# A change to a kernel

A Trainium2 kernel in raw Bass. Each change is traced through the code before it is run; then its result is given, and at the end why.

## The inputs

From the reference program:

~~~python
kernel_name = 'mk_decoder_postln_d1_seqx_r4_be1f2b'
~~~

The reference program's inputs, by name, type and shape:

~~~text
x: float32 [16, 128, 256]
ctx_1024: float32 [16, 128, 256]
L0_attn_Wq: float32 [256, 256]
L0_attn_bq: float32 [256]
L0_attn_Wk: float32 [256, 256]
L0_attn_bk: float32 [256]
L0_attn_Wv: float32 [256, 256]
L0_attn_bv: float32 [256]
L0_attn_Wo: float32 [256, 256]
L0_attn_bo: float32 [256]
L0_attn_ln_g: float32 [256]
L0_attn_ln_b: float32 [256]
L0_xattn_Wq: float32 [256, 256]
L0_xattn_bq: float32 [256]
L0_xattn_Wk: float32 [256, 256]
L0_xattn_bk: float32 [256]
L0_xattn_Wv: float32 [256, 256]
L0_xattn_bv: float32 [256]
L0_xattn_Wo: float32 [256, 256]
L0_xattn_bo: float32 [256]
L0_ffn_wg1: float32 [256, 64]
L0_ffn_bg1: float32 [64]
L0_ffn_wg2: float32 [64, 8]
L0_ffn_w_in: float32 [8, 256, 512]
L0_ffn_w_out: float32 [8, 512, 256]
~~~

## The kernel

This version passes the check below. Parts that the changes do not touch are left out, as marked.

~~~python
from contextlib import ExitStack
import numpy as np
import concourse.bass as bass
from concourse import mybir
f32 = mybir.dt.float32
f16 = mybir.dt.float16
bf16 = mybir.dt.bfloat16
ACT = mybir.ActivationFunctionType
ALU = mybir.AluOpType
AX = mybir.AxisListType
NB, S, D = 16, 128, 256
NH, DH = 16, 16
NE, HID, G = 8, 512, 64
P = 128
KC = D // P
HC = HID // P
WSCALE = 256.0
PSCALE = 64.0
EPS = 1e-5
GT = 2
EARLY = 10
EDGE = (0, EARLY, 14, NB)
NG = len(EDGE) - 1
HALVES = 2
TW = HALVES * P
UNITS = (2 * NB * S + NE * (P - 1)) // P
SMALL = NE + (UNITS - NE) % 2
BIG = (UNITS - SMALL) // HALVES
MAXT = BIG + SMALL
FULL = -(-(2 * S * EARLY - NE * (TW - 1)) // TW)
MID = -(-(2 * S * NB - NE * (TW - 1)) // TW)
NX = 7
AHEAD = MAXT - BIG
CAP = NB * S + TW
RW = D + 6
RB, RG, RI = D, D + 2, D + 4
SPARE = MAXT * TW
CQV, CK, CK2, CV2, NHL = 0, 512, 768, 1024, 1280
FO, FQ2, FO2, NFL = 0, 256, 512, 768
SO, SK2, SO2 = 768, 1280, 1792
RQV, RO, RV2, RO2, NROW = 0, 512, 768, 1024, 1280
VK, VK2, VQ2, VG, VB, NVEC = 0, 2, 4, 6, 8, 10
def decoder_layer(nc, x, ctx, wpack, rows, vecs, wg1, bg1, wg2, w_in, w_out, out):
    bkt = nc.dram_tensor("bkt", (NE * CAP + TW, RW), f32).ap()
    parts = nc.dram_tensor("parts", (SPARE + 2 * NB * S, D), f32).ap()
    es = ExitStack()
    with es:
        def sb(name, shape, dt=f32):
            return es.enter_context(nc.sbuf_tensor(name, shape, dt))
        def pair(name, shape, dt=f32):
            return [sb(f"{name}{i}", shape, dt) for i in range(2)]
        def sem(name):
            return es.enter_context(nc.semaphore(name))
        ident = sb("ident", [P, P])
        identb = sb("identb", [P, P], bf16)
        blockmask = sb("blockmask", [P, P])
        mask2 = sb("mask2", [P, 2])
        bq2m = sb("bq2m", [P, 2, KC])
        pick = sb("pick", [P, 4, P], bf16)
        onesq = sb("onesq", [P, 2, 32])
        mean = sb("mean", [P, P])
        neghalf = sb("neghalf", [P, NB])
        rowb = sb("rowb", [P, NROW])
        vec = sb("vec", [P, NVEC])
        bv2 = sb("bv2", [P, KC])
        weights = sb("weights", [P, 4096])
        wh = weights[:, 0:KC * NHL // 2].bitcast(f16).rearrange("p (k n) -> p k n", k=KC)
        wl = weights[:, KC * NHL // 2:KC * NHL].bitcast(f16).rearrange("p (k n) -> p k n", k=KC)
        wf = weights[:, KC * NHL:KC * (NHL + NFL)].rearrange("p (k n) -> p k n", k=KC)
        scratch = sb("scratch", [P, 4096])
        stage = scratch[:, 0:KC * NHL].rearrange("p (k n) -> p k n", k=KC)
        XC = pair("XC", [P, 2 * KC, P])
        XCTh = pair("XCTh", [P, 2 * KC, P], f16)
        XCTl = pair("XCTl", [P, 2 * KC, P], f16)
        XB = pair("XB", [P, D])
        QV = pair("QV", [P, 2 * D])
        qmax = pair("qmax", [P, NH])
        QS = pair("QS", [P, D])
        QE = pair("QE", [P, D])
        qsum = pair("qsum", [P, NH])
        qrec = pair("qrec", [P, NH])
        kmax = pair("kmax", [P, KC])
        knb = pair("knb", [P, KC])
        KE = pair("KE", [P, KC, P])
        ksum = pair("ksum", [P, KC])
        krec = pair("krec", [P, KC])
        QKT = pair("QKT", [P, 2 * KC, P])
        ST = pair("ST", [P, KC, P])
        OT = pair("OT", [P, KC, P])
        bst = [pair(f"bst{n}_", [P, 6]) for n in range(3)]
        mv = [pair(f"mv{n}_", [P, 2]) for n in range(3)]
        veps = [pair(f"veps{n}_", [P, 1]) for n in range(3)]
        rstd = [pair(f"rstd{n}_", [P, 1]) for n in range(3)]
        R = pair("R", [P, 2, D])
        R1, R2 = ([r[:, k, :] for r in R] for k in range(2))
        X1 = pair("X1", [P, D])
# ... lines 97 to 99 left out
        QM = pair("QM", [P, KC, 2, P])
        QMb = [t[:].bitcast(bf16)[:, :, :, 1:2 * P:2] for t in QM]
        K2b = [t[:].bitcast(bf16)[:, :, 1:2 * P:2] for t in K2]
        NM = pair("NM", [P, 4, 32], bf16)
        MT = pair("MT", [P, P], bf16)
        EW = sb("EW", [P, NE, 2, 2048], f16)
        LS = pair("LS", [P, KC, P])
        RS = pair("RS", [P, KC, P])
        NT = pair("NT", [P, 2, KC, P])
        O2T = [t[:, 0, :, :] for t in NT]
        REC = sb("REC", [P, NB, RW])
        X2T = pair("X2T", [P, KC, P])
        rows_all = sb("rows_all", [P, NB, D])
        EX = [rows_all[:, 8 * p:8 * p + 8, :].rearrange("q b d -> q (b d)")
              .rearrange("q (u j t) -> q u j t", u=4, j=4) for p in range(2)]
        TX = [rows_all[:].rearrange("p b d -> p (b d)")[:, HALVES * RW * k:HALVES * RW * (k + 1)]
              .rearrange("p (f w) -> p f w", f=HALVES) for k in range(NX)]
        XR = [scratch[:, EARLY * P + D * k:EARLY * P + D * (k + 1)] for k in range(3)] + [sb("XR3", [P, D])[:]]
# ... lines 118 to 122 left out
        GG = scratch[:, 0:EARLY // 2 * P].rearrange("g (m t) -> g m t", t=P)
        L = sb("L", [P, NB, NE])
        LE = sb("LE", [P, NB, NE])
# ... lines 126 to 130 left out
        LG = sb("LG", [P, EARLY, NE])
        PLC = sb("PLC", [P, EARLY + 1, NE])
# ... lines 133 to 141 left out
        before = sb("before", [P, P], f16)
# ... lines 143 to 158 left out
        origin = sb("origin", [P, NE + 1])
        at_row = sb("at_row", [P, NB, NE])
        spick = sb("spick", [P, 2, NB, NE])
        dest_f = sb("dest_f", [P, 2, NB])
        dest = sb("dest", [P, 2, NB], mybir.dt.int32)
        pad = sb("pad", [P, NE], mybir.dt.int32)
        spot = HALVES * RW * NX
        free = rows_all[:].rearrange("p b d -> p (b d)")[:, spot:]
        passed = free[:, 0:MAXT * (NE + 1)].rearrange("p (t e) -> p t e", e=NE + 1)
        gate = free[:, 216:216 + 4 * MAXT].rearrange("p (t v f) -> p t v f", v=2, f=HALVES)
        home = free[:, 312:312 + 2 * MAXT].bitcast(mybir.dt.int32).rearrange("p (t f) -> p t f", f=HALVES)
        passed0 = sb("passed0", [P, FULL, NE + 1])
        texp_f = sb("texp_f", [P, MAXT])
        down_f = sb("down_f", [P, MAXT])
        base_f = sb("base_f", [P, MAXT])
        texp = sb("texp", [P, MAXT], mybir.dt.int32)
        base = sb("base", [P, MAXT], mybir.dt.int32)
        mine = sb("mine", [P, HALVES, 2])
        picked = sb("picked", [P, 2, HALVES, 2])
        EW_v = EW[:].rearrange("q e l (p n) -> q e l p n", p=2)
        PT = [EW[:, 2 * k:2 * k + 2, :, :].rearrange("q e l n -> q (e l n)").bitcast(f32)
              .rearrange("q (b d) -> q b d", b=NB) for k in range(2)]
        EWF = [scratch[:, 2048 + 1024 * p:3072 + 1024 * p] for p in range(2)]
        TXh = [t[:].bitcast(f16).rearrange("p (c t) -> p c t", c=KC) for t in (QS[0], QS[1])]
        TXl = [t[:].bitcast(f16).rearrange("p (c t) -> p c t", c=KC) for t in (XB[0], XB[1])]
        HF = [scratch[:, 1024 * k:1024 * k + 1024].rearrange("p (h t) -> p h t", h=HC) for k in range(2)]
        HH = [t[:].bitcast(f16).rearrange("p (h t) -> p h t", h=HC) for t in QV]
        HL = [t[:].rearrange("p k d -> p (k d)").bitcast(f16).rearrange("p (h t) -> p h t", h=HC) for t in R]
        Y = [t[:].rearrange("p c t -> p (c t)").rearrange("p (f d) -> p f d", f=HALVES) for t in QKT]
        fst = sb("fst", [P, NB, 6])
        fmv = sb("fmv", [P, NB, 2])
        fnm = sb("fnm", [P, NB])
        fve = sb("fve", [P, NB])
        frs = sb("frs", [P, NB])
        bank = [es.enter_context(nc.psum_tensor(f"bank{i}", [P, 512], f32)) for i in range(8)]
        def chunks(t, n, w=P):
            return t[:, 0:n * w].rearrange("p (c w) -> p c w", c=n)
        s_w_ld = [sem(f"s_w_ld{q}") for q in range(3)]
        s_wo_ld, s_wo2_ld = sem("s_wo_ld"), sem("s_wo2_ld")
        s_rows_ld, s_vec_ld, s_g_ld, s_bv2_ld = sem("s_rows_ld"), sem("s_vec_ld"), sem("s_g_ld"), sem("s_bv2_ld")
        s_bo_ld, s_bo2_ld = sem("s_bo_ld"), sem("s_bo2_ld")
        s_cst, s_cstb = sem("s_cst"), sem("s_cstb")
        s_prep = sem("s_prep")
        s_bo_ps, s_bo_fold, s_bo2_ps, s_bo2_fold = sem("s_bo_ps"), sem("s_bo_fold"), sem("s_bo2_ps"), sem("s_bo2_fold")
        s_wo_fold, s_mean_ps, s_wo_mid = sem("s_wo_fold"), sem("s_mean_ps"), sem("s_wo_mid")
        s_wsp_h, s_wsp_l = sem("s_wsp_h"), sem("s_wsp_l")
        s_xld = [sem(f"s_xld{p}") for p in range(2)]
        s_cld = [sem(f"s_cld{p}") for p in range(2)]
        s_xcT, s_xcTh, s_xcTl, s_xb = sem("s_xcT"), sem("s_xcTh"), sem("s_xcTl"), sem("s_xb")
        s_qv_ps, s_k_ps, s_qv_sb, s_qmax = sem("s_qv_ps"), sem("s_k_ps"), sem("s_qv_sb"), sem("s_qmax")
        s_qs, s_qe, s_qsum, s_qrec, s_qn = sem("s_qs"), sem("s_qe"), sem("s_qsum"), sem("s_qrec"), sem("s_qn")
        s_km, s_knb, s_ke, s_krec = sem("s_km"), sem("s_knb"), sem("s_ke"), sem("s_krec")
        s_qk_ps, s_qkT, s_st_ps, s_st = sem("s_qk_ps"), sem("s_qkT"), sem("s_st_ps"), sem("s_st")
        s_o_ps, s_oT, s_ao_ps = sem("s_o_ps"), sem("s_oT"), sem("s_ao_ps")
        s_bs = [sem(f"s_bs{n}") for n in range(3)]
        s_mv = [sem(f"s_mv{n}") for n in range(3)]
        s_ve = [sem(f"s_ve{n}") for n in range(3)]
        s_rs = [sem(f"s_rs{n}") for n in range(3)]
        s_r1, s_x1, s_x1b, s_x1T, s_x1sb = sem("s_r1"), sem("s_x1"), sem("s_x1b"), sem("s_x1T"), sem("s_x1sb")
        s_kv_ps, s_k2, s_v2 = sem("s_kv_ps"), sem("s_k2"), sem("s_v2")
        s_q2_ps, s_qm0, s_qm1 = sem("s_q2_ps"), sem("s_qm0"), sem("s_qm1")
        s_nat, s_mx, s_mT_ps, s_mT = sem("s_nat"), sem("s_mx"), sem("s_mT_ps"), sem("s_mT")
        s_sc, s_ex, s_pv = sem("s_sc"), sem("s_ex"), sem("s_pv")
        s_ln, s_rec, s_nt, s_two, s_o2T = sem("s_ln"), sem("s_rec"), sem("s_nt"), sem("s_two"), sem("s_o2T")
        s_ao2, s_r2, s_x2, s_x2T, s_x2sb = sem("s_ao2"), sem("s_r2"), sem("s_x2"), sem("s_x2T"), sem("s_x2sb")
        s_gg, s_l_ps = sem("s_gg"), sem("s_l_ps")
        s_gh, s_gcp = sem("s_gh"), sem("s_gcp")
        s_ewld = [sem(f"s_ewld{q}") for q in range(2)]
        s_sel, s_cnt_ps, s_spare = sem("s_sel"), sem("s_cnt_ps"), sem("s_spare")
        s_lcp, s_pcp = sem("s_lcp"), sem("s_pcp")
        s_off, s_gap, s_le, s_second = sem("s_off"), sem("s_gap"), sem("s_le"), sem("s_second")
        s_rec_ok, s_dest, s_home = sem("s_rec_ok"), sem("s_dest"), sem("s_home")
        s_scat = [sem(f"s_scat{g}") for g in range(NG)]
        s_pad, s_padded = sem("s_pad"), sem("s_padded")
        s_tld = [sem(f"s_tld{k}") for k in range(NX)]
        s_tT, s_tTh, s_tTl = sem("s_tT"), sem("s_tTh"), sem("s_tTl")
        s_y, s_tables = sem("s_y"), sem("s_tables")
        s_yld = [sem(f"s_yld{g}") for g in range(NB // GT)]
        s_blank = sem("s_blank")
        s_ewh, s_ewl, s_up, s_hf = sem("s_ewh"), sem("s_ewl"), sem("s_up"), sem("s_hf")
        s_hh, s_hl, s_dn = sem("s_hh"), sem("s_hl"), sem("s_dn")
        s_put = [[sem(f"s_put{k}{f}") for f in range(HALVES)] for k in range(2)]
        s_fst, s_fve, s_frs = sem("s_fst"), sem("s_fve"), sem("s_frs")
        s_fy, s_outs = sem("s_fy"), sem("s_outs")
        s_fadd, s_fnm = sem("s_fadd"), sem("s_fnm")
        B_XC, B_QV, B_KK, B_QK, B_ST, B_O, B_S0, B_AO, B_X1, B_KV = 4, 0, 7, 0, 1, 3, 4, 6, 3, 2
        B_Q2, B_Q2B, B_MT, B_PV, B_AO2, B_X2, B_GH, B_BO2, B_FOLD = 5, 0, 5, 7, 1, 0, 6, 5, 6
        NAT_BANK, SC_BANK = (0, 7, 6, 5), (2, 1, 4, 3)
        LGP = [bank[(7, 5, 5)[g]][:, 0:(EDGE[g + 1] - EDGE[g]) * NE] for g in range(NG)]
        PLP = [bank[(6, 4, 4)[g]][:, 256:256 + (EDGE[g + 1] - EDGE[g] + 1) * NE] for g in range(NG)]
        def group(b):
            return sum(b >= e for e in EDGE[1:NG])
        def halves(t):
            return HALVES if t < BIG else 1
        def upto(t):
            return HALVES * min(t, BIG) + max(t - BIG, 0)
        def put_of(r, f):
            return len(range(r, MAXT if f == 0 else BIG, 2))
        def past(row, back):
            return not isinstance(row, int) or row >= back
        def split3(pe, dst, a_h, a_l, b_h, b_l, n=KC):
            for c in range(n):
                for i, (a, b) in enumerate(((a_h, b_h), (a_h, b_l), (a_l, b_h))):
                    last = pe.matmul(dst, a(c), b(c), start=(c == 0 and i == 0), stop=(c == n - 1 and i == 2))
            return last
        def one(word, emit):
            step, b = word.split(":")
            emit(step, int(b), int(b) % 2, int(b) // 2)
        def pipeline(head, order, emit, tail):
            steps = [(word[:-2], int(word[-1])) for word in order.split()]
            for word in head.split():
                one(word, emit)
            for i in range(3, NB - 1):
                for step, lag in steps:
                    if 0 <= i - lag < NB + 2 * (step in ("weights", "ewh", "ewl")):
                        emit(step, i - lag, (i - lag) % 2, (i - lag) // 2)
            for word in tail.split():
                one(word, emit)
        block = es.enter_context(nc.Block())
        @block.sync
        def _(sp):
            sp.dma_start(vec[:], vecs).then_inc(s_vec_ld, 16)
            sp.dma_start(stage[:, :, 0:512], wpack[:, :, 0:512]).then_inc(s_w_ld[0], 16)
            def load(half, p):
                sp.dma_start(XC[p][:, 0:KC, :].rearrange("p k d -> p (k d)"), x_v[half, p]).then_inc(s_xld[p], 16)
                sp.dma_start(XC[p][:, KC:2 * KC, :].rearrange("p k d -> p (k d)"), ctx_v[half, p]).then_inc(s_cld[p], 16)
            load(0, 0)
            sp.dma_start(stage[:, :, CK:CK + D], wpack[:, :, CK:CK + D]).then_inc(s_w_ld[1], 16)
            sp.dma_start(rowb[:, RQV:RQV + 2 * D], rows[RQV:RQV + 2 * D].partition_broadcast(P)).then_inc(s_rows_ld, 16)
            load(0, 1)
            sp.dma_start(wf[:, :, FO:FO + 2 * D], wpack[:, :, SO:SO + 2 * D]).then_inc(s_wo_ld, 16)
            sp.dma_start(rowb[:, RO:RO + D], rows[RO:RO + D].partition_broadcast(P)).then_inc(s_bo_ld, 16)
            sp.dma_start(stage[:, :, CK2:CK2 + 2 * D], wpack[:, :, SK2:SK2 + 2 * D]).then_inc(s_w_ld[2], 16)
            sp.dma_start(wf[:, :, FO2:FO2 + D], wpack[:, :, SO2:SO2 + D]).then_inc(s_wo2_ld, 16)
            sp.dma_start(bv2[:], rows[RV2:RV2 + D].rearrange("(k p) -> p k", p=P), allow_slow_non_contiguous=True).then_inc(s_bv2_ld, 16)
            sp.dma_start(rowb[:, RO2:RO2 + D], rows[RO2:RO2 + D].partition_broadcast(P)).then_inc(s_bo2_ld, 16)
            sp.dma_start(wg1_f[:], wg1).then_inc(s_g_ld, 16)
            sp.wait_ge(s_blank, 5)
            for q in range(2):
                sp.dma_start(bg1_c[G * q:G * q + G, :], bg1).then_inc(s_g_ld, 16)
                sp.dma_start(wg2_f[G * q:G * q + G, NE * q:NE * q + NE], wg2).then_inc(s_g_ld, 16)
            def rows_of(first, f=HALVES):
                return bkt[first, :].rearrange("(p f) w -> p f w", f=f)
            blanks = blank[:].unsqueeze(1).to_broadcast([P, HALVES, RW])
            sp.dma_start(rows_of(slice(NE * CAP, NE * CAP + TW)), blanks).then_inc(s_spare, 16)
            def emit(step, b, p, half):
                if step == "load" and past(b, 2):
                    sp.wait_ge(s_xcT, b - 1)
                    sp.wait_ge(s_xb, b - 1)
                    load(half, p)
                if step == "weights" and b >= 2:
                    if b >= 4:
                        sp.wait_ge(s_ewl, b - 3)
                    else:
                        sp.wait_ge(s_wsp_l, KC * 3)
                    sp.dma_start(EWF[p].rearrange("p (k n) -> p k n", k=(KC, HC)[p]), (w_in, w_out)[p][half - 1])\
                      .then_inc(s_ewld[p], 16)
            pipeline("load:2 weights:2",
                     "load/0 weights/0", emit, "load:15 weights:15 weights:16 weights:17")
            def tile_load(t):
                if t >= NX:
                    sp.wait_ge(s_y, upto(t - NX + 1))
                if t == BIG:
                    sp.wait_ge(s_tables, 4)
                n = halves(t)
                first = sp.value_load(base[0:1, t:t + 1], min_val=0, max_val=NE * CAP)
                sp.dma_start(TX[t % NX][:, 0:n, :], rows_of(bass.ds(first, n * P), n)).then_inc(s_tld[t % NX], 16)
            sp.wait_ge(s_spare, 16)
            sp.wait_ge(s_pv, 4 * NB)
            sp.wait_ge(s_tables, 1)
            sp.wait_ge(s_scat[0], 16 * 2 * EARLY)
            for t in range(FULL):
                tile_load(t)
            sp.wait_ge(s_tables, 2)
            for g in range(1, NG):
                sp.wait_ge(s_scat[g], 16 * 2 * (EDGE[g + 1] - EDGE[g]))
            for t in range(FULL, NX):
                tile_load(t)
            sp.wait_ge(s_pad, 1)
            for e in range(NE):
                behind = sp.value_load(pad[0:1, e:e + 1], min_val=0, max_val=NE * CAP - TW)
                sp.dma_start(bkt[bass.ds(behind, P), :], blank[:]).then_inc(s_padded, 16)
            for t in range(NX, MID):
                tile_load(t)
            sp.wait_ge(s_padded, 16 * NE)
            sp.wait_ge(s_tables, 3)
            for t in range(MID, MAXT):
                tile_load(t)
            for f in range(HALVES):
                for r in range(2):
                    sp.wait_ge(s_put[r][f], 16 * put_of(r, f))
            for g in range(NB // GT):
                sp.dma_start(PT[0][:, GT * g:GT * g + GT, :],
                             parts[SPARE:SPARE + NB * S].rearrange("(s b) d -> s b d", b=NB)[:, GT * g:GT * g + GT, :])\
                  .then_inc(s_yld[g], 16)
            for g in range(NB // GT):
                sp.wait_ge(s_fy, GT * (g + 1))
                sp.dma_start(out.rearrange("b p d -> (b p) d").rearrange("(s b) d -> s b d", b=NB)[:, GT * g:GT * g + GT, :],
                             rows_all[:, GT * g:GT * g + GT, :]).then_inc(s_outs, 16)
            sp.wait_ge(s_outs, 16 * (NB // GT))
        @block.gpsimd
        def _(pool):
            pool.memset(ident[:], 0.0).then_inc(s_cst, 1)
            pool.memset(identb[:], 0.0).then_inc(s_cst, 1)
            pool.memset(blockmask[:], 1.0).then_inc(s_cst, 1)
            pool.memset(pick[:], 0.0).then_inc(s_cst, 1)
            pool.memset(neghalf[:], -0.5).then_inc(s_cst, 1)
            pool.memset(mean[:], 1.0 / D).then_inc(s_cst, 1)
            pool.memset(onesq[:], 0.0).then_inc(s_cst, 1)
            for p in range(2):
                pool.memset(NM[p][:], 0.0).then_inc(s_cst, 1)
                pool.memset(V2[p][:], 0.0).then_inc(s_cst, 1)
            pool.wait_ge(s_cst, 11)
            for t in (ident, identb):
                pool.affine_select(out=t[:], in_=t[:], compare_op=ALU.not_equal, fill=1.0, base=0,
                                   pattern=[[-1, P]], channel_multiplier=1).then_inc(s_cstb, 1)
            bm = blockmask[:].rearrange("p (g d) -> p g d", g=8)
            pool.affine_select(out=bm, in_=bm, compare_op=ALU.is_ge, fill=0.0, base=0,
                               pattern=[[-DH, 8], [0, DH]], channel_multiplier=1).then_inc(s_cstb, 1)
            for q in range(2):
                pool.memset(onesq[:, q, DH * q:DH * q + DH], 1.0).then_inc(s_cstb, 1)
            pool.wait_ge(s_cstb, 5)
            pool.affine_select(out=bm, in_=bm, compare_op=ALU.is_ge, fill=0.0, base=DH - 1,
                               pattern=[[DH, 8], [0, DH]], channel_multiplier=-1).then_inc(s_cstb, 1)
            for q in range(4):
                pool.affine_select(out=pick[:], in_=pick[:], compare_op=ALU.not_equal, fill=1.0, base=-32 * q,
                                   pattern=[[-1, 4], [0, P]], channel_multiplier=1).then_inc(s_cstb, 1)
                pool.wait_ge(s_cstb, 7 + q)
            pool.memset(lower[:], 1.0).then_inc(s_cst, 1)
            pool.memset(before[:], 1.0).then_inc(s_cst, 1)
            pool.memset(ones[:], 1.0).then_inc(s_cst, 1)
            pool.memset(origin[:], float(NE * CAP)).then_inc(s_cst, 1)
            pool.memset(wg2_f[:], 0.0).then_inc(s_blank, 1)
            pool.memset(selh[:], 0.0).then_inc(s_blank, 1)
            pool.memset(blank[:, 0:RB], 0.0).then_inc(s_blank, 1)
            pool.memset(blank[:, RG:RW], 0.0).then_inc(s_blank, 1)
            pool.memset(blank[:, RB:RG], -1.0).then_inc(s_blank, 1)
            pool.iota(along_i[:], [[1, 32]], base=0, channel_multiplier=0).then_inc(s_cst, 1)
            pool.iota(ids_i[:], [[P, NB], [NB * S, 2]], base=SPARE, channel_multiplier=1).then_inc(s_cst, 1)
            pool.iota(spare_i[:], [[TW, MAXT], [P, HALVES]], base=0, channel_multiplier=1).then_inc(s_cst, 1)
            pool.wait_ge(s_cst, 18)
            pool.affine_select(out=before[:], in_=before[:], compare_op=ALU.is_ge, fill=0.0, base=-1,
                               pattern=[[1, P]], channel_multiplier=-1).then_inc(s_cstb, 1)
            pool.affine_select(out=lower[:], in_=lower[:], compare_op=ALU.is_ge, fill=0.0, base=-1,
                               pattern=[[1, NE], [-1, NE]], channel_multiplier=0).then_inc(s_cstb, 1)
            def power(n, p, b):
                pool.wait_ge(s_ve[n], b + 1)
                pool.tensor_tensor(rstd[n][p][:], veps[n][p][:], neghalf[:, 0:1], ALU.pow).then_inc(s_rs[n], 1)
            def norm(n, p, b, src, dst, signal):
                power(n, p, b)
                pool.wait_ge(s_cstb, 6)
                pool.wait_ge(s_rs[n], b + 1)
                pool.tensor_scalar(dst, src, mv[n][p][:, 0:1], rstd[n][p][:], ALU.subtract, ALU.mult).then_inc(signal, 1)
            def scatter(n):
                b, k = n // 2, n % 2
                pool.wait_ge(s_rec_ok, group(b) + 1)
                pool.wait_ge(s_dest, group(b) + 1)
                pool.nop(nofuse=True)
                pool.indirect_dma_start(bkt, bass.IndirectOffsetOnAxis(ap=dest[:, k, b:b + 1], axis=0), REC[:, b, :], None)\
                    .then_inc(s_scat[group(b)], 16)
            def emit(step, b, p, half):
                if step == "qs":
                    pool.wait_ge(s_qmax, b + 1)
                    if past(b, 2):
                        pool.wait_ge(s_qe, b - 1)
                    pool.tensor_tensor(QS[p][:].rearrange("p (h d) -> p h d", h=NH),
                                       QV[p][:, 0:D].rearrange("p (h d) -> p h d", h=NH),
                                       qmax[p][:].unsqueeze(2).to_broadcast([P, NH, DH]),
                                       ALU.subtract).then_inc(s_qs, 1)
                if step == "qn":
                    pool.wait_ge(s_qrec, b + 1)
                    pool.tensor_tensor(QE[p][:].rearrange("p (h d) -> p h d", h=NH),
                                       QE[p][:].rearrange("p (h d) -> p h d", h=NH),
                                       qrec[p][:].unsqueeze(2).to_broadcast([P, NH, DH]),
                                       ALU.mult).then_inc(s_qn, 1)
                if step == "xb":
                    pool.wait_ge(s_bo_fold, 1)
                    pool.wait_ge(s_xld[p], 8 * b + 16 - 8 * p)
                    if past(b, 2):
                        pool.wait_ge(s_r1, b - 1)
                    pool.tensor_tensor(XB[p][:], XC[p][:, 0:KC, :].rearrange("p k d -> p (k d)"), rowb[:, RO:RO + D], ALU.add)\
                        .then_inc(s_xb, 1)
                if step == "pw0":
                    if past(b, 2):
                        pool.wait_ge(s_r1, b - 1)
                    power(0, p, b)
                if step == "n1":
                    if past(b, 2):
                        pool.wait_ge(s_x1T, b - 1)
                        pool.wait_ge(s_x1b, b - 1)
                    norm(1, p, b, R1[p], X1[p][:], s_x1)
                if step == "x1b":
                    pool.wait_ge(s_bo2_fold, 1)
                    if past(b, 4):
                        pool.wait_ge(s_r2, b - 3)
                    if b == 0:
                        pool.wait_ge(s_wsp_l, 3 * KC)
                    pool.wait_ge(s_x1, b + 1)
                    pool.tensor_tensor(XR[b % 4], X1[p][:], rowb[:, RO2:RO2 + D], ALU.add)\
                        .then_inc(s_x1b, 1)
                if step == "nr":
                    pool.wait_ge(s_cstb, 6)
                    pool.wait_ge(s_nt, b + 1)
                    pool.tensor_scalar(NT[p][:, 1, :, :], NT[p][:, 1, :, :], -1.0, 2.0, ALU.mult, ALU.add).then_inc(s_two, 1)
                    pool.wait_ge(s_two, b + 1)
                    pool.tensor_tensor(O2T[p], O2T[p], NT[p][:, 1, :, :], ALU.mult).then_inc(s_o2T, 1)
                if step in ("pw1", "pw2"):
                    power(int(step[-1]), p, b)
                if step == "n2":
                    norm(2, p, b, R2[p], REC[:, b, 0:D], s_x2)
                if step == "sc":
                    scatter(b)
            pipeline("qs:0 xb:0 qn:0 qs:1 xb:1 qn:1 pw0:0 n1:0 qs:2 xb:2 x1b:0",
                     "pw0/2 qn/1 n1/2 xb/0 x1b/2 n2/5 nr/4 qs/0", emit,
                     "pw0:13 qn:14 n1:13 xb:15 x1b:13 n2:10 nr:11 qs:15 "
                     "pw0:14 qn:15 n1:14 x1b:14 n2:11 nr:12 pw0:15 "
                     "pw1:15 sc:0 sc:1 sc:2 sc:3 x1b:15 sc:4 sc:5 pw2:12 sc:6 sc:7 sc:8 sc:9 sc:10 sc:11 pw2:13 sc:12 sc:13 sc:14 sc:15 sc:16 "
                     "pw2:14 sc:17 sc:18 sc:19 pw2:15 "
                     "sc:20 sc:21 sc:22 sc:23 sc:24 sc:25 sc:26 sc:27 sc:28 sc:29 sc:30 sc:31")
            def put(t):
                pool.wait_ge(s_home, t + 1)
                for f in range(halves(t)):
                    pool.wait_ge(s_y, upto(t) + f + 1)
                    pool.nop(nofuse=True)
                    pool.indirect_dma_start(parts, bass.IndirectOffsetOnAxis(ap=home[:, t, f:f + 1], axis=0),
                                            Y[t % 2][:, f, :], None).then_inc(s_put[t % 2][f], 16)
            for t in range(MAXT):
                put(t)
            def sum_of_choices(g):
                rows = slice(GT * g, GT * g + GT)
                pool.wait_ge(s_yld[g], 32)
                pool.tensor_tensor(rows_all[:, rows, :], PT[0][:, rows, :], PT[1][:, rows, :], ALU.add).then_inc(s_fadd, 1)
# ... lines 491 to 497 left out
        def _(act):
            act.preload_act_table_set("natural_log_exp_and_others")
            def weights_high(q):
                cols = (slice(0, 512), slice(512, 768), slice(768, 1280))[q]
                act.wait_ge(s_w_ld[q], 16)
                act.activation(wh[:, :, cols], stage[:, :, cols], ACT.Copy, scale=PSCALE).then_inc(s_wsp_h, 1)
            weights_high(0)
            def gate_hidden(lo, hi):
                at = lo % EARLY // 2
                pairs = GG[:, at:at + (hi - lo) // 2, :]
                act.wait_ge(s_gcp, hi // 2)
                act.wait_ge(s_g_ld, 80)
                act.activation(pairs, pairs, ACT.Gelu,
                               bias=bg1_c[:], scale=2.0).then_inc(s_gg, 1)
            def copy(dst, src, signal, scale=1.0):
                act.activation(dst, src, ACT.Copy, scale=scale).then_inc(signal, 1)
            def tile_high(t):
                act.wait_ge(s_tT, t + 1)
                if t >= 2:
                    act.wait_ge(s_up, t - 1)
                n = halves(t) * P
                copy(TXh[t % 2][:, :, 0:n], chunks(bank[7 - t % 2], KC, n), s_tTh)
            def emit(step, b, p, half):
# ... lines 521 to 604 left out
                if step == "gelu":
                    gate_hidden(EDGE[b], EDGE[b + 1])
                if step == "back":
                    act.preload_act_table_set("natural_log_exp_and_others")
                if step == "exps":
                    act.wait_ge(s_off, b + 1)
                    rows = slice(EDGE[b], EDGE[b + 1])
                    act.activation(LE[:, rows, :], L[:, rows, :], ACT.Exp).then_inc(s_le, 1)
                if step == "second":
                    act.wait_ge(s_gap, b + 1)
                    rows = slice(EDGE[b], EDGE[b + 1])
                    act.activation(second[:, rows], gap[:, rows], ACT.Exp).then_inc(s_second, 1)
                if step == "lcp":
# ... lines 618 to 629 left out
                if step == "gcp" and b % 2:
                    act.wait_ge(s_gh, half + 1)
                    if b >= EARLY:
                        act.wait_ge(s_l_ps, 1)
                    copy(GG[:, half % (EARLY // 2), :], bank[B_GH][:, 0:P], s_gcp)
                if step == "ewh" and b >= 2:
                    act.wait_ge(s_ewld[p], 8 * b - 8 * p)
# ... lines 637 to 649 left out
            def hidden(t):
                act.wait_ge(s_up, t + 1)
                if t >= 2:
                    act.wait_ge(s_hl, upto(t - 1))
                    act.wait_ge(s_dn, t - 1)
                n = halves(t)
                hc = HC // n
                for g in range(n):
                    for dst, signal in ((HF, s_hf), (HH, s_hh)):
                        act.activation(dst[t % 2][:, hc * g:hc * g + hc, 0:n * P], chunks(bank[2 * (t % 2) + g], hc, n * P),
                                       ACT.Gelu, scale=2.0 / WSCALE).then_inc(signal, 1)
# ... lines 661 to 681 left out
        def _(dve):
            chain = [0]
            def small(op):
                chain[0] += 1
                op.then_inc(s_prep, 1)
                dve.wait_ge(s_prep, chain[0])
            def weights_low(q):
                dve.wait_ge(s_wsp_h, q + 1)
                cols = (slice(0, 512), slice(512, 768), slice(768, 1280))[q]
                for c in range(KC):
                    dve.scalar_tensor_tensor(wl[:, c, cols], stage[:, c, cols], PSCALE, wh[:, c, cols],
                                             ALU.mult, ALU.subtract).then_inc(s_wsp_l, 1)
            weights_low(0)
            def bo_fold():
                dve.wait_ge(s_bo_ld, 16)
                dve.wait_ge(s_bo_ps, 1)
                dve.tensor_tensor(rowb[:, RO:RO + D], bank[B_AO][:, 0:D], rowb[:, RO:RO + D], ALU.add)\
                   .then_inc(s_bo_fold, 1)
            def wo_middle():
                dve.wait_ge(s_mean_ps, 1)
                for c in range(KC):
                    dve.tensor_tensor(wf[:, c, FO:FO + D], wf[:, c, FO:FO + D], bank[B_AO][:, D:2 * D], ALU.subtract)\
                       .then_inc(s_wo_mid, 1)
            def masks():
                dve.wait_ge(s_cstb, 6)
                small(dve.tensor_reduce(mask2[:], blockmask[:, 0:P:DH].rearrange("p (a q) -> p q a", q=2), AX.X, ALU.add))
                for q in range(2):
                    small(dve.tensor_scalar(bq2m[:, q, :], vec[:, VQ2:VQ2 + KC], mask2[:, q:q + 1], None, ALU.mult))
            def constants():
                dve.wait_ge(s_cstb, 12)
                small(dve.tensor_copy(along[:], along_i[:]))
                small(dve.tensor_scalar(steps[:], along[:], float(TW), None, ALU.mult))
                small(dve.tensor_scalar(ecap[:], along[:, 0:NE], float(CAP), None, ALU.mult))
                small(dve.tensor_scalar(down8[:], along[:, 0:NE], -1.0, float(NE), ALU.mult, ALU.add))
                small(dve.tensor_copy(spare_f[:], spare_i[:]))
                small(dve.tensor_copy(REC[:, :, RI:RI + 2], ids_i[:]))
            def stats(n, p, b, src):
                if past(b, 2):
                    dve.wait_ge((s_rs[0], s_x1, s_x2)[n], b - 1)
                dve.bn_stats(bst[n][p][:], src).then_inc(s_bs[n], 1)
                dve.wait_ge(s_cstb, 6)
                dve.wait_ge(s_bs[n], b + 1)
                dve.bn_aggr(mv[n][p][:], bst[n][p][:]).then_inc(s_mv[n], 1)
                dve.wait_ge(s_mv[n], b + 1)
                grow = (1.0, 1.0, 4.0)[n]
                dve.tensor_scalar(veps[n][p][:], mv[n][p][:, 1:2], grow, grow * EPS, ALU.mult, ALU.add).then_inc(s_ve[n], 1)
            groups = [slice(EDGE[g], EDGE[g + 1]) for g in range(NG)]
            def wide(t):
                return t.unsqueeze(2).to_broadcast([P, t.shape[1], NE])
            def choice(g, k):
                rows = groups[g]
                n = rows.stop - rows.start
# ... lines 734 to 739 left out
                left = logits if k == 0 else rest[:, rows, :]
                mark = REC[:, rows, RB + k]
                small(dve.tensor_reduce(highest[:, k, rows], left, AX.X, ALU.max))
                small(dve.tensor_tensor(score[:, rows, :], left, wide(highest[:, k, rows]), ALU.is_equal))
# ... lines 744 to 753 left out
            def first_gate(g):
                rows = groups[g]
                dve.wait_ge(s_le, g + 1)
                small(dve.tensor_reduce(lsum[:, rows], LE[:, rows, :], AX.X, ALU.add))
                small(dve.reciprocal(lrec[:, rows], lsum[:, rows]))
                small(dve.tensor_scalar(REC[:, rows, RG], lrec[:, rows], 1.0 / WSCALE, None, ALU.mult))
            def second_gate(g):
                rows = groups[g]
                dve.wait_ge(s_second, g + 1)
                dve.tensor_tensor(REC[:, rows, RG + 1], second[:, rows], REC[:, rows, RG], ALU.mult).then_inc(s_rec_ok, 1)
            def destinations(g):
                rows = groups[g]
# ... lines 766 to 775 left out
                small(dve.tensor_reduce(dest_f[:, :, rows], spick[:, :, rows, :], AX.X, ALU.add))
                dve.tensor_copy(dest[:, :, rows], dest_f[:, :, rows]).then_inc(s_dest, 1)
                if g == NG - 1:
                    small(dve.tensor_copy(total[:], place[:, n, :]))
                    dve.tensor_tensor(pad[:], total[:], ecap[:], ALU.add).then_inc(s_pad, 1)
            def over_steps(sizes, first, op):
                small(dve.tensor_tensor(over[:], sizes.unsqueeze(2).to_broadcast([P, NE, NE]),
                                        steps[:, first:first + NE].unsqueeze(1).to_broadcast([P, NE, NE]), op))
                small(dve.tensor_reduce(ntile[:], over[:], AX.X, ALU.add))
            def starts(first):
                small(dve.tensor_tensor(ahead[:], lower[:], ntile[:].unsqueeze(1).to_broadcast([P, NE, NE]), ALU.mult))
                small(dve.tensor_reduce(start[:], ahead[:], AX.X, ALU.add))
                if first:
                    small(dve.tensor_scalar(start[:], start[:], float(first), None, ALU.add))
            def tables_experts(lo, hi, n, hit):
                small(dve.tensor_tensor(end[:], start[:], ntile[:], ALU.add))
                small(dve.tensor_tensor(hit[:, :, 0:NE], end[:].unsqueeze(1).to_broadcast([P, n, NE]),
                                        along[:, lo:hi].unsqueeze(2).to_broadcast([P, n, NE]), ALU.is_le))
                small(dve.tensor_reduce(texp_f[:, lo:hi], hit[:, :, 0:NE], AX.X, ALU.add))
                small(dve.tensor_scalar(down_f[:, lo:hi], texp_f[:, lo:hi], -1.0, float(NE), ALU.mult, ALU.add))
                small(dve.tensor_scalar(texp[:, lo:hi], texp_f[:, lo:hi], float(NE - 1), None, ALU.min))
            def tables(lo, hi, part=None):
                n = hi - lo
                hit = passed[:, lo:hi, :] if lo else passed0[:]
# ... lines 800 to 812 left out
                small(dve.scalar_tensor_tensor(base_f[:, lo:hi], along[:, lo:hi], float(rows), base_f[:, lo:hi],
                                               ALU.mult, ALU.add))
                dve.tensor_scalar(base[:, lo:hi], base_f[:, lo:hi], float(NE * CAP), None, ALU.min).then_inc(s_tables, 1)
            def full_tiles(part):
                if part == 0:
                    over_steps(PLC[:, EARLY, :], 1, ALU.is_ge)
                    starts(0)
                    return
                if part == 1:
                    tables(0, FULL)
                    return
                small(dve.tensor_scalar(room[:], start[:], -1.0, float(FULL), ALU.mult, ALU.add))
                small(dve.tensor_scalar(room[:], room[:], 0.0, None, ALU.max))
                small(dve.tensor_tensor(used[:], room[:], ntile[:], ALU.min))
            def whole_tiles(part):
                if part == 0:
                    over_steps(total[:], 1, ALU.is_ge)
                    small(dve.tensor_tensor(ntile[:], ntile[:], used[:], ALU.subtract))
                    starts(FULL)
                if part == 1:
                    tables(FULL, MID, 0)
                if part == 2:
                    tables(FULL, MID, 1)
            def big_tiles(part):
                if part == 0:
                    small(dve.tensor_scalar(room[:], start[:], -1.0, float(MID), ALU.mult, ALU.add))
                    small(dve.tensor_scalar(room[:], room[:], 0.0, None, ALU.max))
                    small(dve.tensor_tensor(room[:], room[:], ntile[:], ALU.min))
                    small(dve.tensor_tensor(used[:], used[:], room[:], ALU.add))
                    over_steps(total[:], 0, ALU.is_gt)
                if part == 1:
                    small(dve.tensor_copy(odd[:], ntile[:]))
                    small(dve.tensor_scalar(total[:], total[:], float(P), None, ALU.subtract))
                    over_steps(total[:], 0, ALU.is_gt)
                    small(dve.tensor_tensor(odd[:], odd[:], ntile[:], ALU.add))
                    small(dve.tensor_tensor(ntile[:], ntile[:], used[:], ALU.subtract))
                if part == 2:
                    starts(MID)
                    small(dve.tensor_scalar(start[:], start[:], float(BIG), None, ALU.min))
                    small(dve.tensor_scalar(room[:], start[:], -1.0, float(BIG), ALU.mult, ALU.add))
                    small(dve.tensor_tensor(ntile[:], ntile[:], room[:], ALU.min))
# ... lines 854 to 858 left out
            def small_tiles(part):
                if part == 0:
                    small(dve.tensor_copy(used[:], big[:]))
                    small(dve.scalar_tensor_tensor(ntile[:], big[:], -2.0, odd[:], ALU.mult, ALU.add))
                    starts(BIG)
                if part == 1:
                    tables(BIG, MAXT, 0)
                if part == 2:
                    tables(BIG, MAXT, 1)
            def tables_of_round(t):
                if t < 5:
                    big_tiles(t)
                elif t < 8:
                    small_tiles(t - 5)
            def tile_low(t):
                dve.wait_ge(s_tTh, t + 1)
                if t >= 2:
                    dve.wait_ge(s_up, t - 1)
                n = halves(t) * P
                dve.tensor_tensor(TXl[t % 2][:, :, 0:n], chunks(bank[7 - t % 2], KC, n), TXh[t % 2][:, :, 0:n], ALU.subtract)\
                   .then_inc(s_tTl, 1)
            def whose(t):
                n = halves(t)
                rows = TX[t % NX][:, 0:n, :]
                small(dve.tensor_scalar(mine[:, 0:n, :], rows[:, :, RB:RB + 2], down_f[:, t:t + 1], None, ALU.is_equal))
                small(dve.tensor_tensor(picked[:, :, 0:n, :], rows[:, :, RG:RG + 4].rearrange("p f (v k) -> p v f k", v=2),
                                        mine[:, 0:n, :].unsqueeze(1).to_broadcast([P, 2, n, 2]), ALU.mult))
                small(dve.tensor_reduce(gate[:, t, :, 0:n], picked[:, :, 0:n, :], AX.X, ALU.add))
                dve.tensor_tensor(home[:, t, 0:n], gate[:, t, 1, 0:n], spare_f[:, t, 0:n], ALU.max).then_inc(s_home, 1)
            def emit(step, b, p, half):
# ... lines 889 to 1012 left out
                if step == "n2":
                    dve.wait_ge(s_rs[2], b + 1)
                    dve.wait_ge(s_x2, b)
                    dve.tensor_scalar(REC[:, b, 0:D], R2[p], mv[2][p][:, 0:1], rstd[2][p][:], ALU.subtract, ALU.mult).then_inc(s_x2, 1)
                if step in ("choice1", "choice2"):
                    choice(b, int(step[-1]) - 1)
                if step == "gate1":
                    first_gate(b)
                if step == "gate2":
                    second_gate(b)
                if step == "dest":
                    destinations(b)
                if step == "full":
# ... lines 1026 to 1030 left out
            pipeline("XCTl:0 wl:1 consts:0 qvsb:0 qmax:0 kmax:0 bofold:0 XCTl:1 wl:2 qsum:0 krec:0 qvsb:1 qmax:1 kmax:1 womid:0 masks:0 STm:0 qsum:1 krec:1 s0:0 R1:0 s1:0 XCTl:2 STm:1 qvsb:2 qmax:2 kmax:2 qsum:2 krec:2 s0:1 R1:1 s1:1 QM1:0",
# ... lines 1032 to 1034 left out
                     "qsum:15 s1:14 krec:15 "
                     "mx0:13 mx1:13 mx2:13 mx3:13 choice1:0 choice2:0 R2:11 s2:11 ewl:14 STm:15 O2T:12 gate1:0 s0:15 dest:0 gate2:0 "
                     "QM1:14 R1:15 s1:15 "
                     "mx0:14 n1:15 mx1:14 mx2:14 mx3:14 R2:12 s2:12 O2T:13 nr:13 QM1:15 full:0 n2:12 mx0:15 mx1:15 mx2:15 "
                     "mx3:15 R2:13 s2:13 full:1 O2T:14 nr:14 full:2 n2:13 ewl:15 ewl:16 R2:14 s2:14 ewl:17 O2T:15 nr:15 R2:15 s2:15 n2:14 "
                     "choice1:1 n2:15 choice2:1 gate1:1 dest:1 gate2:1 low:0 "
                     "choice1:2 choice2:2 gate1:2 dest:2 gate2:2 whose:0 low:1 whose:1")
            def hidden_low(t):
                n = halves(t)
                hc = HC // n
                for g in range(n):
                    part = slice(hc * g, hc * g + hc)
                    dve.wait_ge(s_hf, upto(t) + g + 1)
                    dve.wait_ge(s_hh, upto(t) + g + 1)
                    if t >= 2:
                        dve.wait_ge(s_dn, t - 1)
                    dve.tensor_tensor(HL[t % 2][:, part, 0:n * P], HF[t % 2][:, part, 0:n * P], HH[t % 2][:, part, 0:n * P],
                                      ALU.subtract).then_inc(s_hl, 1)
            def gated(t):
                dve.wait_ge(s_dn, t + 1)
                for f in range(halves(t)):
                    if t >= 2:
                        dve.wait_ge(s_put[t % 2][f], 16 * (t // 2))
                    dve.scalar_tensor_tensor(Y[t % 2][:, f, :], bank[4 + t % 2][:, f * D:(f + 1) * D],
                                             gate[:, t, 0, f:f + 1], TX[t % NX][:, f, 0:D],
                                             ALU.mult, ALU.add).then_inc(s_y, 1)
# ... lines 1061 to 1084 left out
            def shift_rows(g):
                rows = slice(GT * g, GT * g + GT)
                dve.wait_ge(s_frs, g + 1)
                dve.scalar_tensor_tensor(fnm[:, rows], fmv[:, rows, 0], -1.0, frs[:, rows], ALU.mult, ALU.mult)\
                   .then_inc(s_fnm, 1)
            for g in range(NB // GT):
# ... lines 1091 to 1101 left out
                dve.wait_ge(s_fst, 2 * GT * (g + 1))
                dve.tensor_scalar(fve[:, rows], fmv[:, rows, 1], EPS, None, ALU.add).then_inc(s_fve, 1)
                if g >= 1:
                    shift_rows(g - 1)
            shift_rows(NB // GT - 1)
        @block.tensor
        def _(pe):
            def w(t, col, width):
                return lambda c: t[:, c, col:col + width]
            def feature_major(dst, col, th, tl):
                for f in range(KC):
                    last = split3(pe, dst[:, f * P:(f + 1) * P],
                                  w(wh, col + f * P, P), w(wl, col + f * P, P),
                                  lambda c: th[:, c, :], lambda c: tl[:, c, :])
                return last
            def token_major(dst, col, width, th, tl):
                return split3(pe, dst, lambda c: th[:, c, :], lambda c: tl[:, c, :],
                              w(wh, col, width), w(wl, col, width))
            def full(dst, a, b):
                for c in range(KC):
                    last = pe.matmul(dst, a(c), b(c), start=(c == 0), stop=(c == KC - 1))
                return last
            def turn(dst, src, n):
                for c in range(n):
                    last = pe.transpose(dst[:, c * P:(c + 1) * P], src(c), ident[:])
                return last
            def through(signal, each, part, at):
                if isinstance(at, int):
                    at = min(at, NB - 1)
                    if at < 0:
                        return
                pe.wait_ge(signal, each * at + part)
            def gated_through(at):
                pairs = (min(at, NB - 1) + 1) // 2
                if pairs >= 1:
                    pe.wait_ge(s_gcp, pairs)
            def gate_logits(lo, hi, signal):
                g = group(lo)
                at = EDGE[g]
                ps = LGP[g]
                for b in range(lo, hi, 2):
                    last = pe.matmul(ps[:, (b - at) * NE:(b - at + 2) * NE], GG[:, b % EARLY // 2, :], wg2_f[:],
                                     start=True, stop=True)
                if signal:
                    last.then_inc(s_l_ps, 1)
            def count(dst, b, n, start, stop):
                return pe.matmul(dst.rearrange("p (r e) -> p r e", e=NE), ones[:], selh[:, b, :].unsqueeze(1).to_broadcast([P, n, NE]),
                                 start=start, stop=stop)
            def counts(g):
                lo, hi = EDGE[g], EDGE[g + 1]
                n = hi - lo + 1
                pe.wait_ge(s_sel, g + 1)
                pe.matmul(PLP[g], before[:], selh[:, lo:hi + 1, :].rearrange("p b e -> p (b e)"), start=(g == 0), stop=False)
                for b in range(lo, hi):
                    last = count(PLP[g][:, (b + 1 - lo) * NE:n * NE], b, hi - b, False, b == hi - 1)
                last.then_inc(s_cnt_ps, 1)
            def counts_of_earlier(g):
                pe.wait_ge(s_sel, g)
                pe.wait_ge(s_dest, g)
                for b in range(EDGE[g]):
                    count(PLP[g], b, EDGE[g + 1] - EDGE[g] + 1, b == 0, False)
            def rows32(u):
                return slice(32 * u, 32 * u + 32)
            def tile_turn(t):
                pe.wait_ge(s_tld[t % NX], 16 * (t // NX + 1))
                if t >= 2:
                    pe.wait_ge(s_tTl, t - 1)
                n = halves(t)
                for f in range(n):
                    for c in range(KC):
                        last = pe.transpose(bank[7 - t % 2][:, (c * n + f) * P:(c * n + f + 1) * P],
                                            TX[t % NX][:, f, c * P:(c + 1) * P], ident[:])
                last.then_inc(s_tT, 1)
            def expert_of(t):
                if t in (FULL, MID):
                    pe.wait_ge(s_tables, 2 + (FULL, MID).index(t))
                if t >= BIG:
                    pe.wait_ge(s_tables, 4)
                return pe.value_load(texp[0:1, t:t + 1], min_val=0, max_val=NE - 1)
# ... lines 1181 to 1194 left out
            def down(t, e):
                loaded = None
                n = halves(t)
                pe.wait_ge(s_hl, upto(t + 1))
# ... lines 1199 to 1215 left out
            def emit(step, b, p, half):
# ... lines 1217 to 1309 left out
                if step == "ao":
# ... lines 1311 to 1313 left out
                    gated_through(b - 5)
                    if b - 5 == EARLY:
                        pe.wait_ge(s_pcp, 1)
                    if counted:
# ... lines 1318 to 1423 left out
                if step == "x2T":
                    pe.wait_ge(s_x2, b + 1)
                    through(s_qkT, 1, 1, b + 5)
                    if counted:
# ... lines 1428 to 1430 left out
                        through(s_x2sb, 1, 1, b - 1)
                    turn(bank[B_X2], lambda c: REC[:, b, c * P:(c + 1) * P], KC).then_inc(s_x2T, 1)
                if step == "gh" and b % 2:
                    if b == 1:
# ... lines 1435 to 1444 left out
                if step == "lg":
# ... lines 1446 to 1448 left out
                    if b >= 1:
                        pe.wait_ge(s_sel, b)
                    gate_logits(EDGE[b], EDGE[b + 1], True)
                if step == "cnt":
                    if b == 0:
                        pe.wait_ge(s_gcp, EARLY // 2)
                    counts(b)
                if step == "turn":
# ... lines 1457 to 1488 left out
def kernel(**inputs):
# ... lines 1490 to 1492 left out
    def chunked(m):
        return m.reshape(-1, P, m.shape[-1]).transpose(1, 0, 2)
    order = ["attn_Wq", "attn_Wv", "attn_Wk", "attn_Wo", "xattn_Wq", "xattn_Wk", "xattn_Wv", "xattn_Wo"]
    wpack = chunked(np.concatenate([a["L0_" + n].T for n in order], axis=1))
    rows = np.concatenate([a["L0_" + n] for n in ("attn_bq", "attn_bv", "attn_bo", "xattn_bv", "xattn_bo")])
    vecs = np.concatenate([a["L0_" + n].reshape(KC, P).T
                           for n in ("attn_bk", "xattn_bk", "xattn_bq", "attn_ln_g", "attn_ln_b")], axis=1)
    arrays = {
        "x": a["x"],
# ... lines 1502 to 1513 left out
    args = [nc.dram_tensor(k, v.shape, mybir.dt.from_np(v.dtype), kind="ExternalInput").ap()
            for k, v in arrays.items()]
    out = nc.dram_tensor("out", (NB, S, D), f32, kind="ExternalOutput").ap()
# ... lines 1517 to 1520 left out
~~~

## The check

Each version is built for the chip and then run in the instruction-level simulator with its race detector on. The run must end, and the outputs must be finite and agree with the reference within bounds. A version can fail by a data race, a semaphore race, a deadlock, NaN or inf, wrong values, a read of memory that it has not written, or a refusal by the build. The simulator fills memory that was never written with NaN and refuses most reads of bytes that still belong to an earlier tile.

## Change 1, to the kernel above

~~~diff
--- before.py
+++ after.py
@@ -21,6 +21,7 @@
 EARLY = 10
 EDGE = (0, EARLY, 14, NB)
 NG = len(EDGE) - 1
+FLYING = (2, 3, 3)
 HALVES = 2
 TW = HALVES * P
 UNITS = (2 * NB * S + NE * (P - 1)) // P
@@ -410,11 +411,15 @@
                 pool.wait_ge(s_rs[n], b + 1)
                 pool.tensor_scalar(dst, src, mv[n][p][:, 0:1], rstd[n][p][:], ALU.subtract, ALU.mult).then_inc(signal, 1)
             def scatter(n):
-                b, k = n // 2, n % 2
+                b, choice = n // 2, n % 2
                 pool.wait_ge(s_rec_ok, group(b) + 1)
                 pool.wait_ge(s_dest, group(b) + 1)
+                flying = FLYING[group(b)]
+                k = n - 2 * EDGE[group(b)]
+                if k >= flying:
+                    pool.wait_ge(s_scat[group(b)], 16 * (k - flying + 1))
                 pool.nop(nofuse=True)
-                pool.indirect_dma_start(bkt, bass.IndirectOffsetOnAxis(ap=dest[:, k, b:b + 1], axis=0), REC[:, b, :], None)\
+                pool.indirect_dma_start(bkt, bass.IndirectOffsetOnAxis(ap=dest[:, choice, b:b + 1], axis=0), REC[:, b, :], None)\
                     .then_inc(s_scat[group(b)], 16)
             def emit(step, b, p, half):
                 if step == "qs":
~~~

### Trace

1. The diff, in order.
 - Hunk 1 adds `FLYING = (2, 3, 3)`, one number per scatter group; `NG` is 3.
 - Hunk 2, in `scatter(n)` on GpSimd, renames the old `k` to `choice`, makes `k = n - 2 * EDGE[group(b)]` the position inside the group, and adds `pool.wait_ge(s_scat[group(b)], 16 * (k - flying + 1))` when `k >= flying`. The DMA reads `dest[:, choice, b:b + 1]` and `REC[:, b, :]`, writes `bkt`, and still increments `s_scat[group(b)]` by 16.

2. Names and indices. `EDGE` is (0, 10, 14, 16). For n = 0, b = 0 and choice = 0, as before. For n = 19, b = 9, choice = 1, group 0, k = 19. For n = 20, b = 10, group 1, k = 0. For n = 27, b = 13, k = 7. For n = 28, b = 14, group 2, k = 0; n = 31 gives k = 3. `FLYING` is indexed 0 to 2. `choice` is local to `scatter`; the function `choice` belongs to the vector block, another scope. The offset operand is the same access pattern as before, so dtype, shape and memory are unchanged.

3. Can the new wait block for ever? The tail lists `sc:0` to `sc:31` in ascending order, so k rises by one per call inside a group. At k = 2 with flying 2, the wait is for 16 and two DMAs (32) have been issued. At k = 19 the wait is for 288 and 19 DMAs (304) have been issued. In group 1, k = 7 waits for 80 of 112; in group 2, k = 3 waits for 16 of 48. Each target is below what is already issued, and those DMAs need nothing later from GpSimd. No cycle arises from this line.

4. Do the data hazards change? `REC` and `dest` are still guarded by `s_rec_ok` and `s_dest` before each scatter, and the wait can only delay the issue. The sync queue still waits for the totals: `16 * 2 * EARLY` = 320, then 128 for group 1 and 64 for group 2. Those equal 20, 8 and 4 DMAs, so every increment is required there. Readers of `bkt` remain covered by these lines.

5. Which increments can satisfy the new wait? Take n = 2: DMAs 0 and 1 are both issued on `s_scat[0]` with no completion wait between them, and GpSimd waits for 16. The Trainium skill's DMA page states that SWDGE posts +1 from each of 16 engines, finishing independently, and that two DMAs in flight sharing a semaphore let a wait for an earlier one pass on the later one's early completions. Eight increments from DMA 0 and eight from DMA 1 make 16, with neither landed. So the value 16 does not identify DMA 0.

6. Does a line restrict this? For n = 1, k = 1 is below 2, so it issues without waiting for DMA 0. The `pool.nop(nofuse=True)` is a sequencer instruction and waits for no DMA. Sharing the GpSimd queue does not help, since the same page says two DMAs through one engine are not ordered by it. In the middle, k = 10 waits for 144 with 160 issued: the earlier wait at k = 9, for 128, also passes on a mixture, so several old DMAs may still be partly outstanding. At k = 19, 288 of 304 can likewise miss increments from several DMAs. Groups 1 and 2 repeat it: n = 23 waits for 16 with 48 in flight, n = 31 the same.

7. Is the same pattern present in the printed code already, making it harmless? `s_tld[k]` has one semaphore per slot, and a slot is reloaded only after `s_y`; `s_put[k][f]` is split by parity and half, with its wait at the full issued sum; `s_yld[g]` waits for 32, and of its two loads the printed one gives 16. `s_padded` and `s_outs` are awaited at their totals. Partial-sum waits over concurrent DMAs appear only in the changed line.

8. Weighing. Data, indices and progress hold, and the final totals still protect `bkt`. The first fault is the wait at n = 2, which different increments from DMAs 0 and 1 can meet; nothing downstream needs its meaning, so values would stay right, yet the race detector judges the wait itself. It is met in every group. The forecast is a semaphore race; the remaining doubt is whether the detector accepts a wait used only as a throttle.

Verdict before the run: it fails with a semaphore race (chance of passing: 14 in 100).

### Result

The version failed with a semaphore race.

~~~text
SemaphoreRace: Pool (I-1208) waits for semaphore $209 s_scat0 >= 16, which can be met by Pool (I-1198) (incremented it to 16) and also by Pool (I-1204) (incremented it to 32): on hardware the wait may pass after either.
~~~

## Trying a fix

Step 5 found it: Pool (I-1208) is n = 2 waiting for `s_scat0` >= 16, with I-1198 and I-1204 (n = 0 and 1) both outstanding. The wait must count everything issued; draining each batch of `flying` keeps the bound without new semaphores, in all three groups.

~~~diff
--- before.py
+++ after.py
@@ -417,6 +417,6 @@
                 flying = FLYING[group(b)]
                 k = n - 2 * EDGE[group(b)]
-                if k >= flying:
-                    pool.wait_ge(s_scat[group(b)], 16 * (k - flying + 1))
+                if k >= flying and k % flying == 0:
+                    pool.wait_ge(s_scat[group(b)], 16 * k)
                 pool.nop(nofuse=True)
                 pool.indirect_dma_start(bkt, bass.IndirectOffsetOnAxis(ap=dest[:, choice, b:b + 1], axis=0), REC[:, b, :], None)\
~~~

Each wait now equals the sum of all increments issued on its semaphore: 32, 64, up to 288 in group 0, 48 and 96 in group 1, 48 in group 2. Later increments are ordered after the wait, so none can meet it early. At most `flying` scatters of a group are outstanding. The totals 320, 128 and 64 on the sync queue stay. The DMAs need nothing later from GpSimd, so no deadlock follows; a fault hidden by the first is the small remaining risk. Chance of passing: 95 in 100.

The patched version passed the check.

The run confirms that waits for `16 * k` at each multiple of `flying` pass the check; the patched version was not run on a chip. The patch cures the ambiguous waits in all three groups but adds more order than needed: each batch must land completely before the next is issued. The bound on outstanding scatters stays; the sliding window, in which a new scatter overlaps the rest of the batch before it, is given up. The printed code shows no other place to mend. The text before the run says that the wait must count everything issued, which is stricter than the rule: an increment may stay uncounted if it is ordered after the wait or after the increments that the wait counts.

## Why change 1 failed

A wait below the sum issued names no DMA when an increment it does not count can arrive before those it counts, as with several DMAs issued unordered on one semaphore: the detector's message shows it, and the Trainium skill's DMA page gives the reason. Before the change GpSimd had no such wait, and the sync queue asked for each group's full total.

On a chip the throttle could let a DMA go early, but the printed sync waits still require 320, 128 and 64 before tiles are read, so no data depends on it: here only the checker objects (not run on a chip).

The trace in hindsight. The forecast of the trace was right. Steps 5 and 6 decided it, and both hold. The result settles step 8's doubt: the detector does object to an ambiguous wait, even one used only as a throttle. The message names a wait of group 0 only; the same slip in groups 1 and 2 follows from the arithmetic of step 6. The patched version keeps one semaphore per group and passes, so separate semaphores are not required where a batch may drain first.

To carry over. When a change throttles DMAs by waiting on a shared completion semaphore, check each increment that a wait does not count: it must be ordered after the wait or after the increments that the wait counts. If one is ordered after neither, wait for the full sum at batch boundaries, or give each in-flight slot its own semaphore where the window has to slide.
